# Attention phase: finer placement and earlier reuse of PSUM for the score tiles (`narrow` and `ring`)

A Trainium2 kernel in raw Bass, reviewed for correctness before it was run.

## The reference

~~~python
import numpy as np
import jax
import jax.numpy as jnp
def _softmax(x, axis=-1):
    return jax.nn.softmax(x, axis=axis)
def _gelu(x):
    return jax.nn.gelu(x, approximate=True)
def _silu(x):
    return jax.nn.silu(x)
def _sigmoid(x):
    return jax.nn.sigmoid(x)
def _layernorm(x, axis=-1, eps=1e-05):
    m = jnp.mean(x, axis=axis, keepdims=True)
    v = jnp.var(x, axis=axis, keepdims=True)
    return (x - m) / jnp.sqrt(v + eps)
def _scatter_add(tgt, idx, src, axis=0):
    return tgt.at[idx].add(src)
def _segment_sum(src, seg, n):
    return jax.ops.segment_sum(src, seg, n)
kernel_name = 'mk_sandwich_d1_jaxref_r4_96e569'
def setup_inputs(seed: int=0):
    np.random.seed(seed)
    _w = jnp.asarray
    def _L0_attn_setup():
        import jax, jax.numpy as jnp
        import numpy as np
        import math
        FRAME_SIZE = 144
        GAMMA = 0.5
        NUM_HEADS = 32
        def rotate_half(x):
            x1, x2 = jnp.split(x, 2, axis=-1)
            return jnp.concatenate([-x2, x1], axis=-1)
        def apply_rope(x, freqs):
            return x * jnp.cos(freqs) + rotate_half(x) * jnp.sin(freqs)
        def rope_freqs(length, dim):
            theta = 10000.0 ** (-jnp.arange(0, dim, 2, dtype=jnp.float32) / dim)
            f = jnp.arange(length, dtype=jnp.float32)[:, None] * theta[None, :]
            return jnp.concatenate([f, f], axis=-1)
        key = jax.random.key(seed)
        ks = jax.random.split(key, 9)
        B, T, C = (2, 512, 512)
        s = 0.02
        return {'hidden_states': jax.random.normal(ks[0], (B, T, C), jnp.float32), 'Wq': jax.random.normal(ks[1], (C, C), jnp.float32) * s, 'bq': jnp.zeros((C,), jnp.float32), 'Wk': jax.random.normal(ks[2], (C, C), jnp.float32) * s, 'bk': jnp.zeros((C,), jnp.float32), 'Wv': jax.random.normal(ks[3], (C, C), jnp.float32) * s, 'bv': jnp.zeros((C,), jnp.float32), 'Wo': jax.random.normal(ks[4], (C, C), jnp.float32) * s, 'bo': jnp.zeros((C,), jnp.float32)}
    _L0_attn_in = _L0_attn_setup()
    def _L0_ffn_setup():
        import jax, jax.numpy as jnp
        import numpy as np
        HIDDEN = 512
        INTER = 1408
        B, S = (2, 512)
        def _ternary(key, shape):
            return jax.random.randint(key, shape, -1, 2).astype(jnp.float32)
        key = jax.random.key(seed)
        ks = jax.random.split(key, 7)
        x = jax.random.normal(ks[0], (B, S, HIDDEN), dtype=jnp.float32)
        gate_w = _ternary(ks[1], (INTER, HIDDEN))
        up_w = _ternary(ks[2], (INTER, HIDDEN))
        down_w = _ternary(ks[3], (HIDDEN, INTER))
        gate_s = jax.random.uniform(ks[4], (INTER,), minval=0.01, maxval=0.1, dtype=jnp.float32)
        up_s = jax.random.uniform(ks[5], (INTER,), minval=0.01, maxval=0.1, dtype=jnp.float32)
        down_s = jax.random.uniform(ks[6], (HIDDEN,), minval=0.01, maxval=0.1, dtype=jnp.float32)
        return {'x': x, 'gate_w': gate_w, 'up_w': up_w, 'down_w': down_w, 'gate_s': gate_s, 'up_s': up_s, 'down_s': down_s}
    _L0_ffn_in = _L0_ffn_setup()
    _d = {'L0_attn_hidden_states': _L0_attn_in['hidden_states'], 'L0_attn_Wq': _L0_attn_in['Wq'], 'L0_attn_bq': _L0_attn_in['bq'], 'L0_attn_Wk': _L0_attn_in['Wk'], 'L0_attn_bk': _L0_attn_in['bk'], 'L0_attn_Wv': _L0_attn_in['Wv'], 'L0_attn_bv': _L0_attn_in['bv'], 'L0_attn_Wo': _L0_attn_in['Wo'], 'L0_attn_bo': _L0_attn_in['bo'], 'L0_ffn_gate_w': _L0_ffn_in['gate_w'], 'L0_ffn_up_w': _L0_ffn_in['up_w'], 'L0_ffn_down_w': _L0_ffn_in['down_w'], 'L0_ffn_gate_s': _L0_ffn_in['gate_s'], 'L0_ffn_up_s': _L0_ffn_in['up_s'], 'L0_ffn_down_s': _L0_ffn_in['down_s']}
    _x0 = _d['L0_attn_hidden_states']
    _d['L0_attn_hidden_states'] = jax.random.normal(jax.random.fold_in(jax.random.key(seed), 1), (16, 512, 512), dtype=_x0.dtype)
    del _x0
    return _d
def reference(L0_attn_hidden_states, L0_attn_Wq, L0_attn_bq, L0_attn_Wk, L0_attn_bk, L0_attn_Wv, L0_attn_bv, L0_attn_Wo, L0_attn_bo, L0_ffn_gate_w, L0_ffn_up_w, L0_ffn_down_w, L0_ffn_gate_s, L0_ffn_up_s, L0_ffn_down_s):
    def _L0_attn_ref(hidden_states, Wq, bq, Wk, bk, Wv, bv, Wo, bo):
        import jax, jax.numpy as jnp
        import numpy as np
        import math
        FRAME_SIZE = 144
        GAMMA = 0.5
        NUM_HEADS = 32
        def rotate_half(x):
            x1, x2 = jnp.split(x, 2, axis=-1)
            return jnp.concatenate([-x2, x1], axis=-1)
        def apply_rope(x, freqs):
            return x * jnp.cos(freqs) + rotate_half(x) * jnp.sin(freqs)
        def rope_freqs(length, dim):
            theta = 10000.0 ** (-jnp.arange(0, dim, 2, dtype=jnp.float32) / dim)
            f = jnp.arange(length, dtype=jnp.float32)[:, None] * theta[None, :]
            return jnp.concatenate([f, f], axis=-1)
        B, T, C = hidden_states.shape
        H = NUM_HEADS
        dh = C // H
        def split_heads(x):
            return x.reshape(B, T, H, dh).transpose(0, 2, 1, 3)
        q = split_heads(hidden_states @ Wq.T + bq)
        k = split_heads(hidden_states @ Wk.T + bk)
        v = split_heads(hidden_states @ Wv.T + bv)
        freqs_abs = rope_freqs(T, dh)[None, None]
        q = apply_rope(q, freqs_abs)
        k = apply_rope(k, freqs_abs)
        temporal_ids = jnp.floor((jnp.arange(T) // FRAME_SIZE).astype(jnp.float32) * GAMMA).astype(jnp.int32)
        n_temp = int(math.floor((T - 1) // FRAME_SIZE * GAMMA)) + 1
        freqs_temp = rope_freqs(n_temp, dh)[temporal_ids][None, None]
        q = apply_rope(q, freqs_temp)
        k = apply_rope(k, freqs_temp)
        scores = jnp.einsum('bhqd,bhkd->bhqk', q, k) / math.sqrt(dh)
        causal = jnp.tril(jnp.ones((T, T), dtype=bool))
        scores = jnp.where(causal[None, None], scores, -jnp.inf)
        weights = jax.nn.softmax(scores, axis=-1)
        out = jnp.einsum('bhqk,bhkd->bhqd', weights, v)
        out = out.transpose(0, 2, 1, 3).reshape(B, T, H * dh)
        return out @ Wo.T + bo
    def _L0_ffn_ref(x, gate_w, up_w, down_w, gate_s, up_s, down_s):
        import jax, jax.numpy as jnp
        import numpy as np
        HIDDEN = 512
        INTER = 1408
        B, S = (2, 512)
        def _ternary(key, shape):
            return jax.random.randint(key, shape, -1, 2).astype(jnp.float32)
        b, s, h = x.shape
        xf = x.reshape(b * s, h)
        g = jnp.einsum('th,ih->ti', xf, gate_w) * gate_s
        u = jnp.einsum('th,ih->ti', xf, up_w) * up_s
        hdn = jax.nn.silu(g) * u
        out = jnp.einsum('ti,hi->th', hdn, down_w) * down_s
        return out.reshape(b, s, -1)
    x = L0_attn_hidden_states
    x = x + _layernorm(_L0_attn_ref(_layernorm(x, axis=-1), L0_attn_Wq, L0_attn_bq, L0_attn_Wk, L0_attn_bk, L0_attn_Wv, L0_attn_bv, L0_attn_Wo, L0_attn_bo), axis=-1)
    x = x + _layernorm(_L0_ffn_ref(_layernorm(x, axis=-1), L0_ffn_gate_w, L0_ffn_up_w, L0_ffn_down_w, L0_ffn_gate_s, L0_ffn_up_s, L0_ffn_down_s), axis=-1)
    return x
_drawn_inputs = setup_inputs
def setup_inputs(seed=0):
    import zlib
    import numpy as np
    out = dict(_drawn_inputs(seed))
    spreads = {'L0_attn_bq': (0.0, 0.8),
     'L0_attn_bk': (0.0, 0.8),
     'L0_attn_bv': (0.0, 0.1),
     'L0_attn_bo': (0.0, 0.1)}
    factors = {}
    for name, (base, spread) in spreads.items():
        noise = np.random.default_rng([zlib.crc32(name.encode()), seed]).standard_normal(out[name].shape)
        drawn = base * np.exp(spread * noise) if base else spread * noise
        out[name] = jnp.asarray(drawn.astype(out[name].dtype))
    for name, factor in factors.items():
        out[name] = (out[name] * factor).astype(out[name].dtype)
    return out
~~~

## The kernel before

This version passed the check below.

Parts that the change does not touch are left out, as marked.

~~~python
from contextlib import ExitStack
import numpy as np
import concourse.bass as bass
from concourse import mybir
F32 = mybir.dt.float32
F16 = mybir.dt.float16
I32 = mybir.dt.int32
ALU = mybir.AluOpType
ACT = mybir.ActivationFunctionType
AX = mybir.AxisListType
RMAX = bass.bass_isa.ReduceOp.max
P = 128
NB, T, C = 16, 512, 512
H, DH = 32, 16
NT = T // P
NC = C // P
INTER = 1408
NI = INTER // P
EPS = 1e-5
EXPONENT_BITS = 0x7F800000
HG = 4
NG = H // HG
SLOT = 64
SHIFT_UNIT = 32768.0
NU = 2 * NT
def held(engine, value):
    return value if isinstance(value, int) else engine.to_reg(value)
def wait_if_any(engine, semaphore, value):
    if not isinstance(value, int) or value > 0:
        engine.wait_ge(semaphore, value)
def power_of_two_scales(dve, nc, link, largest_all, power, scale, unscale, reduced):
    dve.wait_ge(reduced, 1)
    link(nc.vector.tensor_scalar(power, largest_all, 2.0 ** -60, 2.0 ** 60, ALU.max, ALU.min))
    link(nc.vector.tensor_scalar(power.bitcast(I32), power.bitcast(I32), EXPONENT_BITS, None, ALU.bitwise_and))
    link(nc.vector.reciprocal(scale, power))
    link(nc.vector.tensor_scalar(scale, scale, 4.0, None, ALU.mult))
    link(nc.vector.tensor_scalar(unscale, power, 0.25, None, ALU.mult))
def attention_phase(nc, x, wT, bias, rope_cos, rope_sin, x1):
    ctx = ExitStack()
    with ctx:
        def sb(name, shape, dt=F32):
            return ctx.enter_context(nc.sbuf_tensor(name, shape, dt))
        def pb(name, shape, dt=F32):
            return ctx.enter_context(nc.psum_tensor(name, shape, dt))
        def sem(name):
            return ctx.enter_context(nc.semaphore(name))
# ... lines 47 to 52 left out
        ident16 = sb("ident16", [P, P], F16)
        causal = sb("causal", [P, T])
        neg_half = sb("neg_half", [P, NT])
        largest = sb("largest", [P, 8])
        largest_all = sb("largest_all", [P, 4])
        power = sb("power", [P, 4])
        scale = sb("scale", [P, 4])
        unscale = sb("unscale", [P, 4])
        exp_scale = sb("exp_scale", [P, 1])
# ... lines 62 to 73 left out
        roped = sb("roped", [P, 3, C])
        qT = sb("qT", [P, 2, 2, T], F16)
        qmT = sb("qmT", [P, 2, 2, T], F16)
        kTz = [sb(f"kTz{j}", [P, 3, 2, T], F16) for j in range(2)]
        probs = sb("probs", [P, NT, HG, T])
        row_max = sb("row_max", [P, 2, NT, HG])
        shift = sb("shift", [P, NT, HG])
# ... lines 81 to 90 left out
        rstd1 = sb("rstd1", [P, NT])
        ring = pb("ring", [P, 4, 512])
        narrow = pb("narrow", [P, 2, 512])
        av = pb("av", [P, T])
        turn = pb("turn", [P, T])
# ... lines 96 to 110 left out
        narrow_full = sem("narrow_full")
        narrow_free = sem("narrow_free")
        xT_hi_done = sem("xT_hi_done")
        aT_hi_done = sem("aT_hi_done")
# ... lines 115 to 126 left out
        st_full = sem("st_full")
        st_read = sem("st_read")
        masked = sem("masked")
        av_done = sem("av_done")
# ... lines 131 to 139 left out
        NS = NG * NU
        AHEAD = NU + 5
        START = -2 * NU
        FRONT = NC + 2 * NT
        FRONT_AT = NS - AHEAD
        FRONT_SLOTS = NS - FRONT_AT - 2
        N_NARROW = FRONT + 2 * NS
        V_AT = {START: [(0, c) for c in range(NC)]}
        V_AT |= {START + n - NC + 1: [divmod(n, NC)] for n in range(NC, NT * NC)}
        RESIDUAL_AT = (5, 7, 9, 11)
        A_AT = {3 * NU + 2: 0, 5 * NU + 2: 1, 7 * NU + 2: 2}
        WEIGH_LAG = 6
        QT_OF_UNIT = (2, 2, 3, 3, 1, 1, 0, 0)
        def transposes_at(w):
            g, u = divmod(w, NU)
            out = []
            if w == START:
                out.append(("q", 0))
            if u == 1 and g + 2 < NG:
                out.append(("k", g + 2))
            if w in A_AT:
                out.append(("a", A_AT[w]))
            if u == 3 and g + 3 < NG:
                out.append(("q", g + 3))
            if u == 5 and 0 <= g + 1 < NG:
                out.append(("m", g + 1))
            if u == 7 and g >= 1:
                out.append(("o", g - 1))
            return out
        turn_uses = [use for w in range(START, NS) for use in transposes_at(w)] + [("o", NG - 1), ("a", NC - 1)]
        N_TURN = len(turn_uses)
        def read_by(kinds, use):
            return sum(kind in kinds for kind, _ in turn_uses[:use])
        BY_ACT, BY_DVE = read_by("qmk", N_TURN), read_by("koa", N_TURN)
        def weighed_at(w):
            n = (w - WEIGH_LAG) // 2
            return n if n >= 0 and w % 2 == 0 and n < NG * NT else None
        def unit_of_maximum(s):
            g, u = divmod(s, NU)
            return g, QT_OF_UNIT[u], u % 2
        block = ctx.enter_context(nc.Block())
        @block.sync
        def _(sp):
            for n in range(4):
                sp.dma_start(probs[:, n, :, :], wT[n]).then_inc(weights_in, 16)
            for n in range(4):
                sp.dma_start(bias_sb[:, n, :], bias[n]).then_inc(tables_in, 16)
            sp.dma_start(cos_sb[:, :, :], rope_cos).then_inc(tables_in, 16)
            sp.dma_start(sin_sb[:, :, :], rope_sin).then_inc(tables_in, 16)
            sp.dma_start(xn[:, :, :], x[0, :, :, :]).then_inc(x_in, 16)
            sp.dma_start(xr[:, :, :], x[0, :, :, :]).then_inc(xr_in, 16)
            def sequence(i, last):
                if not last:
                    sp.wait_ge(narrow_full, N_NARROW * i + NC)
                    sp.dma_start(xn[:, :, :], x[i + 1, :, :, :]).then_inc(x_in, 16)
                if not isinstance(i, int) or i > 0:
                    sp.wait_ge(x1_ready, i)
                    sp.dma_start(x1[i - 1, :, :, :], xr[:, :, :]).then_inc(x1_out, 16)
                    sp.wait_ge(x1_out, 16 * i)
                    sp.dma_start(xr[:, :, :], x[i, :, :, :]).then_inc(xr_in, 16)
            sequence(0, False)
            with sp.Fori(1, NB - 1) as i:
                sequence(i, False)
            sequence(NB - 1, True)
            sp.wait_ge(x1_ready, NB)
            sp.dma_start(x1[NB - 1, :, :, :], xr[:, :, :]).then_inc(x1_out, 16)
            sp.wait_ge(x1_out, 16 * NB)
        @block.gpsimd
        def _(pool):
            nc.gpsimd.memset(ident[:, :], 0.0).then_inc(consts, 1)
            nc.gpsimd.memset(ident16[:, :], 0.0).then_inc(consts, 1)
            nc.gpsimd.memset(causal[:, :], 0.0).then_inc(consts, 1)
            nc.gpsimd.memset(neg_half[:, :], -0.5).then_inc(consts, 1)
            pool.wait_ge(consts, 4)
            for m in (ident, ident16):
                nc.gpsimd.affine_select(out=m[:, :], in_=m[:, :], compare_op=ALU.not_equal, fill=1.0, base=0,
                                        pattern=[[-1, P]], channel_multiplier=1).then_inc(consts, 1)
            tri = causal[:, T - P:T]
            nc.gpsimd.affine_select(out=tri, in_=tri, compare_op=ALU.is_ge, fill=-1e38, base=0,
                                    pattern=[[-1, P]], channel_multiplier=1).then_inc(consts, 1)
# ... lines 220 to 235 left out
            def mask(i, n):
                kt = n % NT
                exps_done = held(pool, NS * i + 2 * n + 2)
                pool.wait_ge(consts, 7)
                pool.wait_ge(st_read, exps_done)
                d = probs[:, kt, :, P * kt:P * kt + P]
                nc.gpsimd.affine_select(out=d, in_=d, compare_op=ALU.is_ge, fill=0.0, base=0,
                                        pattern=[[0, HG], [1, P]], channel_multiplier=-1).then_inc(masked, 1)
# ... lines 244 to 250 left out
            def sequence(i, last):
                if not isinstance(i, int) or i > 0:
                    inverse_root(i - 1, var1_ready, var1[:, :], rstd1[:, :], rstd1_ready)
                for w in range(2, NS + 1):
                    if (not isinstance(i, int) or i > 0) and w in RESIDUAL_AT:
                        residual(i - 1, RESIDUAL_AT.index(w))
# ... lines 257 to 277 left out
        def _(act):
            def high_of_x(i, c):
                act.wait_ge(narrow_full, N_NARROW * i + c + 1)
                nc.scalar.activation(xT_hi[:, c, :], narrow[:, c % 2, :], ACT.Copy).then_inc(xT_hi_done, 1)
            def high_of_k_or_q(i, n):
                t = n % NT
                act.wait_ge(roped_done, 2 * NT * i + n + 1)
                src = roped[:, n % 3, :].rearrange("p (h o d) -> p h o d", h=H, o=1).broadcast_to([P, H, 2, DH])
                dst = (ks if n < NT else qs)[:, t, :, :].rearrange("p h (s d) -> p h s d", d=DH)
                dst = dst[:, :, 0:2, :] if n < NT else dst[:, :, 0:3:2, :]
                nc.scalar.activation(dst, src, ACT.Copy).then_inc(qk_hi, 1)
            def front(i, f):
                if f < NC:
                    high_of_x(i, f)
                elif f >= NC + 2:
                    high_of_k_or_q(i, f - NC - 2)
            def high_of_attention(i, c):
                act.wait_ge(turn_full, N_TURN * i + turn_uses.index(("a", c)) + 1)
                nc.scalar.activation(aT_hi[:, c, :], turn[:, :], ACT.Copy).then_inc(aT_hi_done, 1)
            def read_transposed(i, kind, g):
                act.wait_ge(turn_full, N_TURN * i + turn_uses.index((kind, g)) + 1)
                if kind == "k":
                    dst, src = kTz[1][SLOT:P, g % 3, :, :], turn16[SLOT:P]
                else:
                    dst, src = (qT if kind == "q" else qmT)[:, g % 2, :, :], turn16
                nc.scalar.activation(dst, src, ACT.Copy).then_inc(turn_read_act, 1)
            def exponentials(i, w):
                g, u = divmod(w, NU)
                kt, pair = divmod(u, 2)
                if g > 0:
                    act.wait_ge(av_done, NG * NT * i + NT * (g - 1) + kt + 1)
                act.wait_ge(st_full, NS * i + w + 1)
                bank = 2 * (w % 2)
                nc.scalar.activation(probs[:, kt, 2 * pair:2 * pair + 2, P * kt:T], ring[:, bank:bank + 2, 0:T - P * kt],
                                     ACT.Exp, scale=exp_scale[:, 0:1]).then_inc(st_read, 1)
            def read_weighed(i, g):
                act.wait_ge(av_done, NG * NT * i + NT * (g + 1))
                nc.scalar.activation(oT[:, :], av[:, :], ACT.Copy).then_inc(oT_ready, 1)
            def sequence(i, last):
                for w in range(START, NS):
                    g, u = divmod(w, NU)
                    if u == 5 and g >= 1:
                        read_weighed(i, g - 1)
                    if w >= 0:
                        exponentials(i, w)
                    for kind, n in transposes_at(w):
                        if kind in "qmk":
                            read_transposed(i, kind, n)
                        elif kind == "a":
                            high_of_attention(i, n)
                    if not last and 0 <= w - FRONT_AT < FRONT_SLOTS:
                        front(i + 1, w - FRONT_AT)
                if not last:
                    front(i + 1, FRONT - 1)
                read_weighed(i, NG - 1)
                if not last:
                    front(i + 1, FRONT)
                high_of_attention(i, NC - 1)
                if not last:
                    front(i + 1, FRONT + 1)
            act.wait_ge(setup_done, 1)
            for f in range(FRONT + 2):
                front(0, f)
            with act.Fori(0, NB - 1) as i:
# ... lines 342 to 344 left out
        def _(dve):
# ... lines 346 to 359 left out
            for n in range(4):
                nc.vector.tensor_reduce(largest[:, n:n + 1], probs[:, n, :, :], AX.XY, ALU.max,
                                        apply_absolute_value=True)
                last = nc.vector.tensor_reduce(largest[:, 4 + n:5 + n], bias_sb[:, n, :], AX.X, ALU.max,
# ... lines 364 to 366 left out
            nc.vector.tensor_tensor(largest[:, 0:4], largest[:, 0:4], largest[:, 4:8], ALU.max).then_inc(largest_ready, 1)
            power_of_two_scales(dve, nc, setup, largest_all[:, :], power[:, :], scale[:, :],
                                unscale[:, :], largest_reduced)
            for n in range(3):
                nc.vector.tensor_scalar(bias_sb[:, n, :], bias_sb[:, n, :], scale[:, n:n + 1], None, ALU.mult)
            nc.vector.tensor_scalar(exp_scale[:, :], unscale[:, 0:1], unscale[:, 1:2], DH ** -0.5, ALU.mult, ALU.mult)
            nc.vector.tensor_scalar(out_unscale[:, :], unscale[:, 2:3], unscale[:, 3:4], None, ALU.mult)
            for n in range(4):
                last = nc.vector.tensor_scalar(w_hi[:, n, :, :], probs[:, n, :, :], scale[:, n:n + 1], None, ALU.mult)
            setup(last)
            for n in range(4):
                last = nc.vector.scalar_tensor_tensor(w_lo[:, n, :, :], probs[:, n, :, :], scale[:, n:n + 1],
                                                      w_hi[:, n, :, :], ALU.mult, ALU.subtract)
            last.then_inc(setup_done, 1)
# ... lines 381 to 406 left out
            def low_of_x(i, c):
                dve.wait_ge(xT_hi_done, NC * i + c + 1)
                nc.vector.tensor_tensor(xT_lo[:, c, :], narrow[:, c % 2, :], xT_hi[:, c, :],
                                        ALU.subtract).then_inc(narrow_free, 1)
            def low_of_attention(i, c):
                dve.wait_ge(aT_hi_done, NC * i + c + 1)
                nc.vector.tensor_tensor(aT_lo[:, c, :], turn[:, :], aT_hi[:, c, :],
                                        ALU.subtract).then_inc(turn_read_dve, 1)
            def bias_and_cosine(i, n):
                t, which = n % NT, 1 - n // NT
                wait_if_any(dve, turned_done, 2 * NT * i + n - 1)
                dve.wait_ge(narrow_full, N_NARROW * i + NC + n + 1)
                nc.vector.tensor_tensor(biased[:, n % 2, :], narrow[:, (NC + n) % 2, :], bias_sb[:, which, :],
                                        ALU.add).then_inc(narrow_free, 1)
                await_step(narrow_free, N_NARROW * i + NC + n + 1)
                r = roped[:, n % 3, :].rearrange("p (h d) -> p h d", h=H)
                nc.vector.tensor_tensor(r, biased[:, n % 2, :].rearrange("p (h d) -> p h d", h=H),
# ... lines 424 to 429 left out
            def low_of_k_or_q(i, n):
                t = n % NT
                dst, at = (ks, 2 * DH) if n < NT else (qs, DH)
                dve.wait_ge(qk_hi, 2 * NT * i + n + 1)
                nc.vector.tensor_tensor(dst[:, t, :, at:at + DH],
                                        roped[:, n % 3, :].rearrange("p (h d) -> p h d", h=H),
                                        dst[:, t, :, 0:DH], ALU.subtract).then_inc(qk_lo, 1)
            def front(i, f):
                n = f - NC
                if n < 0:
                    low_of_x(i, f)
                    return
                if n < 2 * NT:
                    bias_and_cosine(i, n)
                if n >= 2:
                    low_of_k_or_q(i, n - 2)
                if n == NT:
                    nc.vector.memset(qs[:, :, :, 3 * DH:3 * DH + 2], 0.0)
                if 1 <= n <= 2 * NT:
                    add_sine(i, n - 1)
            def bias_v(i, t):
                dve.wait_ge(v_full, NT * i + t + 1)
                nc.vector.tensor_tensor(vs[:, t, :, 0:DH], ring[:, t, :].rearrange("p (h d) -> p h d", h=H),
                                        bias_sb[:, 2, :].rearrange("p (h d) -> p h d", h=H),
                                        ALU.add).then_inc(v_read, 1)
            def read_k(i, g):
                dve.wait_ge(turn_full, N_TURN * i + turn_uses.index(("k", g)) + 1)
                nc.vector.tensor_copy(kTz[0][0:SLOT, g % 3, :, :], turn16[0:SLOT]).then_inc(turn_read_dve, 1)
            def maximum(i, s, j):
                g, qt, pair = unit_of_maximum(s)
                n = P * (qt + 1)
                filled = held(dve, N_NARROW * i + FRONT + 2 * s + j + 1)
                dve.wait_ge(consts, 7)
                dve.wait_ge(narrow_full, filled)
                nc.vector.tensor_tensor_reduce(
                    out=narrow[:, j, 0:n], in0=narrow[:, j, 0:n], in1=causal[:, T - n:T], scale=1.0,
                    scalar=-3e38, op0=ALU.add, op1=ALU.max,
                    accum_out=row_max[:, g % 2, qt, 2 * pair + j:2 * pair + j + 1]).then_inc(narrow_free, 1)
            def maxima_beside_q(i, g, part):
                m = qs[:, :, HG * g:HG * (g + 1), :]
                if part == 0:
                    await_step(narrow_free, N_NARROW * i + FRONT + 2 * NU * (g + 1))
                    nc.vector.tensor_scalar(shift[:, :, :], row_max[:, g % 2, :, :], -1.0 / SHIFT_UNIT, None,
                                            ALU.mult).then_inc(shift_step, 1)
                elif part == 1:
                    await_step(shift_step, 2 * NG * i + 2 * g + 1)
                    nc.vector.tensor_copy(m[:, :, :, 3 * DH], shift[:, :, :]).then_inc(shift_step, 1)
                else:
                    await_step(shift_step, 2 * NG * i + 2 * g + 2)
                    nc.vector.tensor_tensor(m[:, :, :, 3 * DH + 1], shift[:, :, :], m[:, :, :, 3 * DH],
                                            ALU.subtract).then_inc(shift_ready, 1)
            def reciprocal_of_sums(i, g):
                dve.wait_ge(turn_full, N_TURN * i + turn_uses.index(("o", g)) + 1)
                o = turn[:, :].rearrange("p (t h c) -> p t h c", t=NT, c=32)
                nc.vector.reciprocal(recip[:, :, :], o[:, :, :, DH]).then_inc(recip_done, 1)
            def divide_by_sums(i, g):
                if g == 0:
                    wait_if_any(dve, x1_ready, i)
                await_step(recip_done, NG * i + g + 1)
                o = turn[:, :].rearrange("p (t h c) -> p t h c", t=NT, c=32)
                r = recip[:, :, :].rearrange("p t (h o) -> p t h o", o=1).broadcast_to([P, NT, HG, DH])
                dst = attn[:, :, HG * DH * g:HG * DH * (g + 1)].rearrange("p t (h d) -> p t h d", h=HG)
                nc.vector.tensor_tensor(dst, o[:, :, :, 0:DH], r, ALU.mult).then_inc(turn_read_dve, 1)
            def bias_of_projected(i, t):
                dve.wait_ge(out_full, NT * i + t + 1)
                nc.vector.scalar_tensor_tensor(attn[:, t, :], ring[:, t, :], out_unscale[:, 0:1],
                                               bias_sb[:, 3, :], ALU.mult, ALU.add).then_inc(out_read, 1)
            def statistics_of_projected(i, t):
# ... lines 498 to 521 left out
            def sequence(i, last):
                for w in range(START, NS):
                    g, u = divmod(w, NU)
                    s = w + AHEAD
                    if 0 <= s < NS:
                        maximum(i, s, 0)
                    if s % NU == 0 and 0 < s <= NS:
                        maxima_beside_q(i, s // NU - 1, 0)
                    if s % NU == 1 and 1 < s <= NS + 1:
                        maxima_beside_q(i, s // NU - 1, 2)
                    if u == 0 and g >= 2:
                        reciprocal_of_sums(i, g - 2)
                    for t, c in V_AT.get(w - 1, []):
                        if c == NC - 1:
                            bias_v(i, t)
                    if 0 <= s < NS:
                        maximum(i, s, 1)
                    if s % NU == 0 and 0 < s <= NS:
                        maxima_beside_q(i, s // NU - 1, 1)
                    if u == 0 and g >= 2:
                        divide_by_sums(i, g - 2)
# ... lines 543 to 563 left out
                if not last:
                    front(i + 1, FRONT - 1)
                reciprocal_of_sums(i, NG - 1)
                divide_by_sums(i, NG - 1)
                if not last:
                    front(i + 1, FRONT)
                low_of_attention(i, NC - 1)
                if not last:
                    front(i + 1, FRONT + 1)
                for t in range(NT):
                    bias_of_projected(i, t)
# ... lines 575 to 578 left out
            normalise_x(0)
            for f in range(FRONT + 2):
                front(0, f)
            sequence(0, False)
# ... lines 583 to 585 left out
            for step in range(2 * NT + 3):
                end_of_projection(NB - 1, step)
        @block.tensor
        def _(pe):
            def three_products(out, a_hi, a_lo, b_hi, b_lo, first, last):
                nc.tensor.matmul(out, a_hi, b_hi, start=first, stop=False)
                nc.tensor.matmul(out, a_hi, b_lo, start=False, stop=False)
                return nc.tensor.matmul(out, a_lo, b_hi, start=False, stop=last)
            def project(out, hi, lo, w, t, channel_tiles):
                for c in channel_tiles:
                    last = three_products(out, hi[:, c, P * t:P * (t + 1)], lo[:, c, P * t:P * (t + 1)],
                                          w_hi[:, w, c, :], w_lo[:, w, c, :], c == 0, c == NC - 1)
                return last
            def front(i, f):
                if f == 0:
                    pe.wait_ge(xn_ready, i + 1)
                if f == NC:
                    pe.wait_ge(narrow_free, N_NARROW * i + NC)
                wait_if_any(pe, narrow_free, N_NARROW * i + f - 1)
                bank = narrow[:, f % 2, :]
                if f < NC:
                    for t in range(NT):
                        last = nc.tensor.transpose(bank[:, P * t:P * (t + 1)], xn[:, t, P * f:P * (f + 1)], ident[:, :])
                else:
                    n = f - NC
                    last = project(bank, xT_hi, xT_lo, 1 - n // NT, n % NT, range(NC))
                last.then_inc(narrow_full, 1)
            def transposed(i, kind, n):
                use = turn_uses.index((kind, n))
                if use == 0:
                    wait_if_any(pe, turn_read_dve, BY_DVE * i)
                else:
                    if turn_uses[use - 1][0] in "qmk":
                        pe.wait_ge(turn_read_act, BY_ACT * i + read_by("qmk", use))
                    if turn_uses[use - 1][0] in "koa":
                        pe.wait_ge(turn_read_dve, BY_DVE * i + read_by("koa", use))
                if kind in "qkm":
                    if kind == "m":
                        pe.wait_ge(shift_ready, NG * i + n + 1)
                    elif n == 0:
                        pe.wait_ge(qk_lo, 2 * NT * (i + 1))
                    src = ks if kind == "k" else qs
                    for pair in range(2):
                        for t in range(NT):
                            h = HG * n + 2 * pair
                            last = nc.tensor.transpose(turn16[:, pair, P * t:P * (t + 1)],
                                                       src[:, t, h:h + 2, :].rearrange("p h s -> p (h s)"), ident16[:, :])
                elif kind == "o":
                    pe.wait_ge(oT_ready, NG * i + n + 1)
                    for t in range(NT):
                        last = nc.tensor.transpose(turn[:, P * t:P * (t + 1)], oT[:, P * t:P * (t + 1)], ident[:, :])
                else:
                    pe.wait_ge(turn_read_dve,
                               BY_DVE * i + read_by("koa", turn_uses.index(("o", 2 * n + 1)) + 1))
                    for t in range(NT):
                        last = nc.tensor.transpose(turn[:, P * t:P * (t + 1)], attn[:, t, P * n:P * (n + 1)], ident[:, :])
                last.then_inc(turn_full, 1)
            def score(i, s, j):
                g, qt, pair = unit_of_maximum(s)
                if s % NU == 0 and j == 0:
                    placed = max(turn_uses.index(("q", g)), turn_uses.index(("k", g))) + 1
                    pe.wait_ge(turn_read_act, BY_ACT * i + read_by("qmk", placed))
                    pe.wait_ge(turn_read_dve, BY_DVE * i + read_by("koa", turn_uses.index(("k", g)) + 1))
                wait_if_any(pe, narrow_free, N_NARROW * i + FRONT + 2 * s + j - 1)
                nc.tensor.matmul(narrow[:, j, 0:P * (qt + 1)], qT[:, g % 2, pair, P * qt:P * (qt + 1)],
                                 kTz[j][:, g % 3, pair, 0:P * (qt + 1)], start=True, stop=True).then_inc(narrow_full, 1)
            def score_transposed(i, w):
                g, u = divmod(w, NU)
                kt, pair = divmod(u, 2)
                if u == 0:
                    pe.wait_ge(turn_read_act, BY_ACT * i + read_by("qmk", turn_uses.index(("m", g)) + 1))
                if w < 2:
                    pe.wait_ge(v_read, NT * i + 2 * w + 2)
                else:
                    pe.wait_ge(st_read, NS * i + w - 1)
                for j in range(2):
                    last = nc.tensor.matmul(ring[:, 2 * (w % 2) + j, 0:T - P * kt],
                                            kTz[j][:, g % 3, pair, P * kt:P * (kt + 1)],
                                            qmT[:, g % 2, pair, P * kt:T], start=True, stop=True)
                last.then_inc(st_full, 1)
            def weigh(i, n):
                g, kt = divmod(n, NT)
                pe.wait_ge(masked, NG * NT * i + n + 1)
                if n == 0:
                    pe.wait_ge(v_read, NT * (i + 1))
                if kt == 0:
                    wait_if_any(pe, oT_ready, NG * i + g)
                for j in range(HG):
                    last = nc.tensor.matmul(av[32 * j:32 * j + 32, P * kt:T], vs[:, kt, HG * g + j, :],
                                            probs[:, kt, j, P * kt:T], start=kt == 0, stop=kt == NT - 1,
                                            tile_position=(0, 32 * j), skip_group_check=True)
                last.then_inc(av_done, 1)
            def sequence(i, last):
                for w in range(START, NS):
                    s = w + AHEAD
                    if 0 <= s < NS:
                        score(i, s, 0)
                    if w >= 0:
                        score_transposed(i, w)
                    if 0 <= s < NS:
                        score(i, s, 1)
                    if weighed_at(w) is not None:
                        weigh(i, weighed_at(w))
                    for kind, n in transposes_at(w):
                        transposed(i, kind, n)
                    for t, c in V_AT.get(w, []):
                        if c == 0:
                            wait_if_any(pe, out_read, NT * (i - 1) + t + 1)
                        done = project(ring[:, t, :], xT_hi, xT_lo, 2, t, (c,))
                        if c == NC - 1:
                            done.then_inc(v_full, 1)
                    if not last and 0 <= w - FRONT_AT < FRONT_SLOTS:
                        front(i + 1, w - FRONT_AT)
                def project_out(tokens, channel_tiles):
                    for t in tokens:
                        last = project(ring[:, t, :], aT_hi, aT_lo, 3, t, channel_tiles)
                        if NC - 1 in channel_tiles:
                            last.then_inc(out_full, 1)
                early = range(NC - 1)
                weigh(i, NG * NT - 3)
                if not last:
                    front(i + 1, FRONT - 1)
                weigh(i, NG * NT - 2)
                weigh(i, NG * NT - 1)
                pe.wait_ge(st_read, NS * (i + 1))
                pe.wait_ge(turn_read_dve, BY_DVE * i + read_by("koa", turn_uses.index(("a", NC - 2)) + 1))
                project_out((0, 1), early)
# ... lines 713 to 719 left out
            pe.wait_ge(consts, 7)
            for f in range(FRONT):
                front(0, f)
            sequence(0, False)
# ... lines 724 to 726 left out
def ffn_phase(nc, x1, gateT, upT, downT, gate_s, up_s, down_s, out):
    ctx = ExitStack()
    with ctx:
        def sb(name, shape, dt=F32):
            return ctx.enter_context(nc.sbuf_tensor(name, shape, dt))
        def pb(name, shape, dt=F32):
            return ctx.enter_context(nc.psum_tensor(name, shape, dt))
        def sem(name):
            return ctx.enter_context(nc.semaphore(name))
# ... lines 736 to 748 left out
        power = sb("f_power", [P, 4])
        scale = sb("f_scale", [P, 4])
        unscale = sb("f_unscale", [P, 4])
        gate_scale = sb("gate_scale", [P, NI])
# ... lines 753 to 851 left out
        def _(act):
            def sequence(i):
# ... lines 854 to 856 left out
                def gate(b):
                    act.wait_ge(gate_full, NI * i + b + 1)
                    wait_if_any(act, hidden_done, NI * i + b - 1)
                    nc.scalar.activation(silu[:, b % 2, :], gu[:, 2 * (b % 2), :], ACT.Silu,
                                         scale=gate_scale[:, b:b + 1]).then_inc(silu_done, 1)
                gate(0)
                for b in range(NI):
# ... lines 864 to 873 left out
        def _(dve):
# ... lines 875 to 884 left out
            nc.vector.tensor_reduce(largest[:, 4:5], scales[:, 1, :], AX.X, ALU.max,
                                    apply_absolute_value=True).then_inc(largest_ready, 1)
            power_of_two_scales(dve, nc, setup, largest_all[:, 0:3], power[:, 0:3], scale[:, 0:3],
                                unscale[:, 0:3], largest_reduced)
            bound = power[:, 3:4]
# ... lines 890 to 893 left out
            setup(nc.vector.tensor_scalar(bound.bitcast(I32), bound.bitcast(I32), EXPONENT_BITS, None, ALU.bitwise_and))
            setup(nc.vector.reciprocal(scale[:, 3:4], bound))
            setup(nc.vector.tensor_scalar(scale[:, 3:4], scale[:, 3:4], 2.0 ** 14, None, ALU.mult))
            setup(nc.vector.tensor_scalar(unscale[:, 3:4], bound, 2.0 ** -14, None, ALU.mult))
            nc.vector.tensor_scalar(gate_scale[:, :], scales[:, 0, :], unscale[:, 0:1], None, ALU.mult)
            nc.vector.tensor_scalar(up_scale[:, :], scales[:, 1, :], unscale[:, 1:2], scale[:, 3:4], ALU.mult, ALU.mult)
            nc.vector.tensor_scalar(down_row[:, :], down_row[:, :], unscale[:, 2:3], unscale[:, 3:4], ALU.mult, ALU.mult)
            pairs = ((gate_hi, gate_lo), (up_hi, up_lo), (down_hi, down_lo))
            for n, (hi, lo) in enumerate(pairs):
                last = nc.vector.tensor_scalar(hi[:, :, :], raw[n][:, :, :], scale[:, n:n + 1], None, ALU.mult)
            setup(last)
            for n, (hi, lo) in enumerate(pairs):
                last = nc.vector.scalar_tensor_tensor(lo[:, :, :], raw[n][:, :, :], scale[:, n:n + 1], hi[:, :, :],
                                                      ALU.mult, ALU.subtract)
            setup(last)
# ... lines 909 to 994 left out
            finish(NB - 1)
        @block.tensor
        def _(pe):
            def sequence(i, with_rest):
                pe.wait_ge(xn_ready, i + 1)
                wait_if_any(pe, hidden_done, NI * i)
                for c in range(NC):
                    for t in range(NT):
                        last = nc.tensor.transpose(gu[:, c, P * t:P * (t + 1)], xn[:, t, P * c:P * (c + 1)], ident[:, :])
                    last.then_inc(xT_full, 1)
                def inner(hi, lo, b, bank):
                    cols = slice(P * b, P * (b + 1))
                    for c in range(NC):
                        nc.tensor.matmul(gu[:, bank, :], hi[:, c, cols], xT_hi[:, c, :], start=c == 0, stop=False)
                        end = c == NC - 1
                        last = nc.tensor.matmul(gu[:, bank, :], hi[:, c, cols], xT_lo[:, c, :], start=False,
# ... lines 1011 to 1060 left out
def kernel(**inputs):
# ... lines 1062 to 1076 left out
    ap = {n: nc.dram_tensor(n, a.shape, mybir.dt.from_np(a.dtype), kind="ExternalInput").ap() for n, a in arrays.items()}
    x1 = nc.dram_tensor("x1", (NB, P, NT, C), F32, kind="Internal").ap()
    out = nc.dram_tensor("out", (NB, P, NT, C), F32, kind="ExternalOutput").ap()
# ... lines 1080 to 1085 left out
~~~

## The change

Causal score tiles shrink with the query or key tile, so the short ones need not take a whole slot of PSUM. In `narrow`, short maximum tiles alternate between the two halves of their bank, so TensorE can write the next tile before VectorE has finished the last. In `ring`, a short transposed pair is packed into one bank instead of two, and the four short units of a group get banks 0 to 3. The waits on `narrow_free` and `st_read` are loosened to match, so TensorE runs further ahead of VectorE and ScalarE.

~~~diff
--- before.py
+++ after.py
@@ -176,8 +176,23 @@
             return n if n >= 0 and w % 2 == 0 and n < NG * NT else None
         def unit_of_maximum(s):
             g, u = divmod(s, NU)
             return g, QT_OF_UNIT[u], u % 2
+        def columns_of_maximum(s):
+            n = P * (QT_OF_UNIT[s % NU] + 1)
+            start = T // 2 * (s % 2) if n <= T // 2 else 0
+            return slice(start, start + n)
+        def maximum_released(s):
+            short = [QT_OF_UNIT[u % NU] < NT // 2 for u in (s - 1, s)]
+            return 2 if all(short) else 1
+        ST_BANK = (0, 2, 0, 2, 0, 1, 2, 3)
+        ST_RELEASED = (3, 2, 2, 2, 2, 3, 3, 4)
+        def transposed_scores_at(w):
+            u = w % NU
+            n = T - P * (u // 2)
+            if 2 * n <= T:
+                return ring[:, ST_BANK[u], 0:2 * n].rearrange("p (j n) -> p j n", j=2)
+            return ring[:, ST_BANK[u]:ST_BANK[u] + 2, 0:n]
         block = ctx.enter_context(nc.Block())
         @block.sync
         def _(sp):
             for n in range(4):
@@ -306,10 +321,9 @@
                 kt, pair = divmod(u, 2)
                 if g > 0:
                     act.wait_ge(av_done, NG * NT * i + NT * (g - 1) + kt + 1)
                 act.wait_ge(st_full, NS * i + w + 1)
-                bank = 2 * (w % 2)
-                nc.scalar.activation(probs[:, kt, 2 * pair:2 * pair + 2, P * kt:T], ring[:, bank:bank + 2, 0:T - P * kt],
+                nc.scalar.activation(probs[:, kt, 2 * pair:2 * pair + 2, P * kt:T], transposed_scores_at(w),
                                      ACT.Exp, scale=exp_scale[:, 0:1]).then_inc(st_read, 1)
             def read_weighed(i, g):
                 act.wait_ge(av_done, NG * NT * i + NT * (g + 1))
                 nc.scalar.activation(oT[:, :], av[:, :], ACT.Copy).then_inc(oT_ready, 1)
@@ -457,13 +471,14 @@
                 nc.vector.tensor_copy(kTz[0][0:SLOT, g % 3, :, :], turn16[0:SLOT]).then_inc(turn_read_dve, 1)
             def maximum(i, s, j):
                 g, qt, pair = unit_of_maximum(s)
                 n = P * (qt + 1)
+                at = columns_of_maximum(s)
                 filled = held(dve, N_NARROW * i + FRONT + 2 * s + j + 1)
                 dve.wait_ge(consts, 7)
                 dve.wait_ge(narrow_full, filled)
                 nc.vector.tensor_tensor_reduce(
-                    out=narrow[:, j, 0:n], in0=narrow[:, j, 0:n], in1=causal[:, T - n:T], scale=1.0,
+                    out=narrow[:, j, at], in0=narrow[:, j, at], in1=causal[:, T - n:T], scale=1.0,
                     scalar=-3e38, op0=ALU.add, op1=ALU.max,
                     accum_out=row_max[:, g % 2, qt, 2 * pair + j:2 * pair + j + 1]).then_inc(narrow_free, 1)
             def maxima_beside_q(i, g, part):
                 m = qs[:, :, HG * g:HG * (g + 1), :]
@@ -645,10 +660,10 @@
                 if s % NU == 0 and j == 0:
                     placed = max(turn_uses.index(("q", g)), turn_uses.index(("k", g))) + 1
                     pe.wait_ge(turn_read_act, BY_ACT * i + read_by("qmk", placed))
                     pe.wait_ge(turn_read_dve, BY_DVE * i + read_by("koa", turn_uses.index(("k", g)) + 1))
-                wait_if_any(pe, narrow_free, N_NARROW * i + FRONT + 2 * s + j - 1)
-                nc.tensor.matmul(narrow[:, j, 0:P * (qt + 1)], qT[:, g % 2, pair, P * qt:P * (qt + 1)],
+                wait_if_any(pe, narrow_free, N_NARROW * i + FRONT + 2 * (s - maximum_released(s)) + j + 1)
+                nc.tensor.matmul(narrow[:, j, columns_of_maximum(s)], qT[:, g % 2, pair, P * qt:P * (qt + 1)],
                                  kTz[j][:, g % 3, pair, 0:P * (qt + 1)], start=True, stop=True).then_inc(narrow_full, 1)
             def score_transposed(i, w):
                 g, u = divmod(w, NU)
                 kt, pair = divmod(u, 2)
@@ -656,11 +671,11 @@
                     pe.wait_ge(turn_read_act, BY_ACT * i + read_by("qmk", turn_uses.index(("m", g)) + 1))
                 if w < 2:
                     pe.wait_ge(v_read, NT * i + 2 * w + 2)
                 else:
-                    pe.wait_ge(st_read, NS * i + w - 1)
+                    wait_if_any(pe, st_read, NS * i + w - ST_RELEASED[u] + 1)
                 for j in range(2):
-                    last = nc.tensor.matmul(ring[:, 2 * (w % 2) + j, 0:T - P * kt],
+                    last = nc.tensor.matmul(transposed_scores_at(w)[:, j, :],
                                             kTz[j][:, g % 3, pair, P * kt:P * (kt + 1)],
                                             qmT[:, g % 2, pair, P * kt:T], start=True, stop=True)
                 last.then_inc(st_full, 1)
             def weigh(i, n):
~~~

## The check

The check is the build for the chip, then a run in the instruction-level simulator with its race detector on. The run must end, and the outputs must be finite and agree with the reference within bounds. The ways it can end:

A. it passes
B. a data race: two accesses to the same memory (SBUF, PSUM or DRAM) that nothing orders, a PSUM bank conflict among them
C. a semaphore race: a wait that different increments can meet, or an increment or clear that is not ordered with a wait and can change what the wait sees
D. deadlock or hang: instructions wait on each other for ever, whether the build finds the cycle, the simulator stops, or the run times out
E. NaN or inf turns up in an output or on the way
F. wrong values: finite, but they differ from the reference by more than the check allows
G. a read of memory that was never written or still holds another tile's data, or an access out of bounds
H. the build refuses the kernel: no space, an operand or instruction that the hardware rules do not allow, or a check of the builder such as low-precision accumulation
I. the chip stops the program with an error

## The review, before the run

Constants: NT=4, NU=8, NS=64, AHEAD=13, FRONT=12, N_NARROW=140. PSUM is full: `ring` takes 4 banks, `narrow` 2, `av` 1 and `turn` 1. Each `narrow[:, j, :]` is 512 fp32, which is exactly one bank.

**`narrow`, the riskiest part.** TensorE writes it in `score`. VectorE reads it and writes it back in place in `maximum`. Only `narrow_free` holds TensorE back.
- `QT_OF_UNIT` gives these columns: units 0-1 0:384, units 2-3 0:512, unit 4 0:256, unit 5 256:512, unit 6 0:128, unit 7 256:384.
- `maximum_released` returns 2 for units 5, 6 and 7, and 1 otherwise.
- By bytes this is safe. Unit 5 waits for unit 3, unit 6 for unit 4, unit 7 for unit 5, and the next unit 0 for unit 7. No tile overwrites columns that are still unread.

By bank it is not safe. Take batch 0, s=5, j=0.
- The matmul waits for `narrow_free` >= 12 + 2*(5-2) + 0 + 1 = 19, which is the increment of `maximum(3, 0)`.
- `maximum(4, 0)` gives increment 21, so it may still be running.
- It works on `narrow[:, 0, 0:256]` while TensorE writes `narrow[:, 0, 256:512]`: the same bank, on all 128 partitions.
- The old wait was 12 + 10 + 0 - 1 = 21, which ordered the two.

The Trainium skill's PSUM page says that two engines on one bank and quadrant collide even at disjoint columns. The chip neither arbitrates nor stalls; it raises an error, and data can be wrong. Splitting a bank by columns therefore does not separate the engines.

Could another wait order them? s=5 falls at w=-8.
- Between `score(4, 0)` and `score(5, 0)`, TensorE issues `score(4, 1)` and V projections, and no wait there covers `maximum(4, 0)`.
- In later groups the waits between units 4 and 5 are on `st_read` (`v_read` for w<2), `oT_ready` and turn reads. At w%8 = 7 the "o" transpose needs only `oT_ready` and earlier turn reads.
- `score` of unit 6 against `maximum` of unit 5 is equally unordered, as is unit 7 against unit 6.
- The pattern recurs in every group and for both j.

The rest of the kernel keeps engines apart by bank or by quadrant. For example, the "k" copy splits `turn16` at partition 64.

**`ring`.** Units 0 to 7 use banks 0-1, 2-3, 0-1, 2-3, 0, 1, 2, 3. The last earlier readers are:
- unit 0: previous unit 5, distance 3
- unit 1: previous unit 7, distance 2
- units 2, 3 and 4: distance 2
- unit 5: unit 2, distance 3
- unit 6: unit 3, distance 3
- unit 7: unit 3, distance 4

`ST_RELEASED` matches every entry, and here the tiles in flight sit in different banks. For w<2 the `v_read` wait is unchanged. `project_out` still waits for `st_read` at `NS * (i + 1)`.

**Two matmuls in one bank.** Both have `start=True, stop=True`. The second clears written-bits but not data, nothing accumulates afterwards, and ScalarE reads only after `st_full`. Safe.

**Shapes.** For kt=2, 2n=512, and for kt=3, 2n=256; both fit one bank. `rearrange("p (j n) -> p j n", j=2)` gives the same [P, 2, n] as the exponential's destination. The mask slice `causal[:, T - n:T]` keeps its width.

**Semaphore counts.** Increments per batch are unchanged, and each loosened semaphore still has one incrementing engine. Every new wait is no stricter than the old one, so no new deadlock arises. The batch boundary holds: `front(i + 1, 0)` waits for 140(i+1)-1, which covers `maximum(63, 0)`, and f=1 waits for all 140.

**Numerics.** Values, row maxima and scaling are unchanged.

The least trusted place is `wait_if_any(pe, narrow_free, ... 2 * (s - maximum_released(s)) + j + 1)` together with the half-bank `columns_of_maximum`. The main chance of a pass is a detector that compares bytes only.

A 0.16, B 0.76, C 0.01, D 0.01, E 0.01, F 0.01, G 0.01, H 0.02, I 0.01

Forecast: B

## The result

The version failed with a data race.

~~~text
PsumBankConflict: PSUM bank conflict (core 0): PE WRITE(narrow) and the earlier DVE WRITE(narrow) both use PSUM bank 4, partitions 0-31, and nothing orders them: the earlier instruction is DVE instruction #105 and engine PE is only synchronized with DVE instructions through #104. Two engines may not access one 2048-byte PSUM bank within the same 32-partition quadrant at the same time, reads included and whether or not their bytes overlap (here partitions 0-127 on DVE and 0-127 on PE): the bank is one single-ported RAM per partition and the hardware does not arbitrate. On trn2 the NEFF runs to completion and NRT reports TRAINIUM_NC_ERROR_TYPE_PSUM_COLLISION (NRT_EXEC_COMPLETED_WITH_ERR, code 1004), a colliding read can return corrupted data and a colliding Activation or DVE write is mostly dropped; measured for every pairing of a PE write, an Activation read or write and a DVE read or write in one block, clean across quadrants and across banks. Order the two with a semaphore wait, or put them on different banks. (neuron-cc's scheduler fences such pairs, in a pass concourse does not run; Tile serializes the accesses to each PSUM bank.)
Prior Instruction I-1670 : DVE TENSOR_TENSOR_REDUCE_ADD_MAX wait:S[narrow_full]>=21 out=[dt.float32@narrow_set:[[1024, 128], [1, 256]], dt.float32@row_max_set+4:[[32, 128], [1, 1]]] in=[dt.float32@narrow_set:[[1024, 128], [1, 256]], dt.float32@causal_set+256:[[512, 128], [1, 256]], -300000000000000000000000000000000000000, 1] isa_opcode=174 verify=True op_name=TENSOR_TENSOR_REDUCE_ADD_MAX rd1_en=True subdim=0 shape=CustomDveShape.TTSS imm2=0.0 row=1 perf_max=0 stateful=False 
Current Instruction I-4091 :  PE Matmult wait:S[narrow_free]>=19 out=[dt.float32@narrow_set+256:[[1024, 128], [1, 256]]] in=[dt.float16@kTz0_set+512:[[3072, 128], [1, 256]], dt.float16@qT_set+640:[[2048, 128], [1, 128]]] start_tensor_calc=True stop_tensor_calc=True tile_size=(128, 128) tile_position=(0, 0)  update:S[narrow_full]++1
~~~

## The repair

A later version passed the same check. Against the failing version:

~~~diff
--- before.py
+++ after.py
@@ -171,25 +171,18 @@
         def read_by(kinds, use):
             return sum(kind in kinds for kind, _ in turn_uses[:use])
         BY_ACT, BY_DVE = read_by("qmk", N_TURN), read_by("koa", N_TURN)
         def weighed_at(w):
             n = (w - WEIGH_LAG) // 2
             return n if n >= 0 and w % 2 == 0 and n < NG * NT else None
         def unit_of_maximum(s):
             g, u = divmod(s, NU)
             return g, QT_OF_UNIT[u], u % 2
-        def columns_of_maximum(s):
-            n = P * (QT_OF_UNIT[s % NU] + 1)
-            start = T // 2 * (s % 2) if n <= T // 2 else 0
-            return slice(start, start + n)
-        def maximum_released(s):
-            short = [QT_OF_UNIT[u % NU] < NT // 2 for u in (s - 1, s)]
-            return 2 if all(short) else 1
         ST_BANK = (0, 2, 0, 2, 0, 1, 2, 3)
         ST_RELEASED = (3, 2, 2, 2, 2, 3, 3, 4)
         def transposed_scores_at(w):
             u = w % NU
             n = T - P * (u // 2)
             if 2 * n <= T:
                 return ring[:, ST_BANK[u], 0:2 * n].rearrange("p (j n) -> p j n", j=2)
             return ring[:, ST_BANK[u]:ST_BANK[u] + 2, 0:n]
         block = ctx.enter_context(nc.Block())
@@ -466,24 +459,23 @@
                 nc.vector.tensor_tensor(vs[:, t, :, 0:DH], ring[:, t, :].rearrange("p (h d) -> p h d", h=H),
                                         bias_sb[:, 2, :].rearrange("p (h d) -> p h d", h=H),
                                         ALU.add).then_inc(v_read, 1)
             def read_k(i, g):
                 dve.wait_ge(turn_full, N_TURN * i + turn_uses.index(("k", g)) + 1)
                 nc.vector.tensor_copy(kTz[0][0:SLOT, g % 3, :, :], turn16[0:SLOT]).then_inc(turn_read_dve, 1)
             def maximum(i, s, j):
                 g, qt, pair = unit_of_maximum(s)
                 n = P * (qt + 1)
-                at = columns_of_maximum(s)
                 filled = held(dve, N_NARROW * i + FRONT + 2 * s + j + 1)
                 dve.wait_ge(consts, 7)
                 dve.wait_ge(narrow_full, filled)
                 nc.vector.tensor_tensor_reduce(
-                    out=narrow[:, j, at], in0=narrow[:, j, at], in1=causal[:, T - n:T], scale=1.0,
+                    out=narrow[:, j, 0:n], in0=narrow[:, j, 0:n], in1=causal[:, T - n:T], scale=1.0,
                     scalar=-3e38, op0=ALU.add, op1=ALU.max,
                     accum_out=row_max[:, g % 2, qt, 2 * pair + j:2 * pair + j + 1]).then_inc(narrow_free, 1)
             def maxima_beside_q(i, g, part):
                 m = qs[:, :, HG * g:HG * (g + 1), :]
                 if part == 0:
                     await_step(narrow_free, N_NARROW * i + FRONT + 2 * NU * (g + 1))
                     nc.vector.tensor_scalar(shift[:, :, :], row_max[:, g % 2, :, :], -1.0 / SHIFT_UNIT, None,
                                             ALU.mult).then_inc(shift_step, 1)
                 elif part == 1:
@@ -655,20 +647,20 @@
                     for t in range(NT):
                         last = nc.tensor.transpose(turn[:, P * t:P * (t + 1)], attn[:, t, P * n:P * (n + 1)], ident[:, :])
                 last.then_inc(turn_full, 1)
             def score(i, s, j):
                 g, qt, pair = unit_of_maximum(s)
                 if s % NU == 0 and j == 0:
                     placed = max(turn_uses.index(("q", g)), turn_uses.index(("k", g))) + 1
                     pe.wait_ge(turn_read_act, BY_ACT * i + read_by("qmk", placed))
                     pe.wait_ge(turn_read_dve, BY_DVE * i + read_by("koa", turn_uses.index(("k", g)) + 1))
-                wait_if_any(pe, narrow_free, N_NARROW * i + FRONT + 2 * (s - maximum_released(s)) + j + 1)
-                nc.tensor.matmul(narrow[:, j, columns_of_maximum(s)], qT[:, g % 2, pair, P * qt:P * (qt + 1)],
+                wait_if_any(pe, narrow_free, N_NARROW * i + FRONT + 2 * s + j - 1)
+                nc.tensor.matmul(narrow[:, j, 0:P * (qt + 1)], qT[:, g % 2, pair, P * qt:P * (qt + 1)],
                                  kTz[j][:, g % 3, pair, 0:P * (qt + 1)], start=True, stop=True).then_inc(narrow_full, 1)
             def score_transposed(i, w):
                 g, u = divmod(w, NU)
                 kt, pair = divmod(u, 2)
                 if u == 0:
                     pe.wait_ge(turn_read_act, BY_ACT * i + read_by("qmk", turn_uses.index(("m", g)) + 1))
                 if w < 2:
                     pe.wait_ge(v_read, NT * i + 2 * w + 2)
                 else:
~~~

## Which parts matter

Each of these was run through the same check:

- only the part of the repair at lines 480 to 480 (from `out=narrow[:, j, at], in0=narrow[:, j, at], in1=causal[:, T - n:T], sc`) of the failing version: failed with a data race, as before
- only the part of the repair at lines 664 to 665 (from `wait_if_any(pe, narrow_free, N_NARROW * i + FRONT + 2 * (s - maximum_r`) of the failing version: passed the check

## Why

**Cause.** Two new helpers are involved, and the loosened wait is the one that makes the race. `columns_of_maximum` puts short score tiles in alternate halves of one `narrow` bank. `maximum_released` then lets TensorE write one half while VectorE may still work on the other. Bytes do not overlap, but the bank is the same, and so are all four 32-partition quadrants.

**The printed pair, counted out in batch 0, j = 0.**
- The earlier instruction waits for `S[narrow_full]>=21`. In `maximum`, `filled` is 140·0 + 12 + 2s + 0 + 1, so s = 4. Unit 4 has `QT_OF_UNIT` 1, hence columns 0:256. This matches `out=[dt.float32@narrow_set:[[1024, 128], [1, 256]]`.
- The current instruction waits for `S[narrow_free]>=19` and writes `narrow_set+256`, 256 columns. For s = 5, units 4 and 5 are both short, so `maximum_released` is 2 and the wait is 12 + 2·(5 − 2) + 0 + 1 = 19. The operand offsets agree: `kTz0_set+512` is pair 1, and `qT_set+640` is 512 + 128·1.
- Value 19 is reached by `maximum(3, 0)`. `score(4, 1)`, the previous score on TensorE, waits for 20, which is `maximum(3, 1)`. Nothing that TensorE waits for covers `maximum(4, 0)`, which raises `narrow_free` to 21. That fits the message: synchronised through #104, conflict with #105. The DVE numbering itself is not printed beyond that.
- `ring` fills banks 0 to 3, so `narrow[:, 0, :]` is bank 4, the bank named.

The old wait, `N_NARROW * i + FRONT + 2 * s + j - 1`, gives 21 for this tile, so TensorE would have waited for `maximum(4, 0)`. By the same arithmetic units 6 and 7 also wait two tiles back. The printed report names one pair, so no run shows those pairs reported.

**What removes it.** The run of parts decides: restoring only lines 664 to 665 passes, and restoring only line 480 fails as before. Line 480 moves VectorE's columns but leaves TensorE's wait loose, so both engines can still be in the bank at once. Lines 664 to 665 bring back the wait for the previous tile in the same bank. That is a real order through a semaphore, so it cures the race rather than silencing the detector.

The two lines of that part were not run apart. The wait does the ordering; moving the matmul's columns orders nothing. Restoring the wait alone and keeping the half-bank columns on both sides should also be race-free (not run), but the split would then gain nothing.

**What the passing part leaves behind.** With lines 664 to 665 alone, the matmul writes `0:P * (qt + 1)`, while `maximum` still reads `at`. For unit 5 that is 256:512 and for unit 7 it is 256:384, columns the matmul of that unit did not write. They still hold unit 3's scores as `maximum` wrote them back, with `causal` added.

The probable reason the check passes is that this maximum is only a per-row shift under a softmax, which cancels in `divide_by_sums` while it stays finite and moderate. No run shows this reason. Line 480 is therefore not needed against the race, but it is needed so that `maximum` reads the tile just written.

**Unrelated to the fault.** Deleting `columns_of_maximum`, `maximum_released` and `at` is clean-up. The `ring` packing with `ST_BANK` and `ST_RELEASED` stays in the repaired version, which passed.

## On a chip

Yes, if the two instructions' accesses overlap in time: the Trainium skill's PSUM page reports, as measured on trn2, that a TensorE write and a VectorE read or write in one bank and quadrant raise `PSUM_COLLISION` even at disjoint columns. The run then ends with status 1004, colliding reads can return wrong data, and colliding VectorE writes are mostly dropped.

## The review in hindsight

The review was right, and down to the instruction pair: `score(5, 0)` at wait 19 against `maximum(4, 0)`, both in one PSUM bank, which the message numbers 4.

The deciding step was to refuse the byte argument after proving it. It showed that no tile overwrites unread columns, then asked the same question per bank, computed 19 against the 21 that `maximum(4, 0)` supplies, and looked for any other TensorE wait between `score(4, 0)` and `score(5, 0)`. It also saw that the old wait gave 21, and it separated `ring`, where tiles in flight sit in different banks; the repaired version keeps that part.

Its claim that units 6 and 7 are unordered in the same way follows from the same arithmetic, though the printed report does not name them. No real flaw stands out.

## What to carry to other kernels

When a change packs two tiles into one PSUM bank and loosens a wait because their columns are disjoint, check the order per 2 KiB bank and 32-partition quadrant, not per byte alone. Compute the wait value for one concrete tile and ask which engine may still be in that bank at that count. When a placement is undone, undo the producer's and the consumer's columns together: here the run that restored only the matmul and its wait passed, although `maximum` then read, for units 5 and 7, columns that the unit's matmul had not written.
